# A change to a kernel

A Trainium2 kernel in raw Bass. Each change is traced through the code before it is run; then its result is given, and at the end why.

## The inputs

The reference program's inputs, by name, type and shape:

~~~text
x: float32 [8, 128, 256]
ctx_512: float32 [8, 128, 64]
L0_attn_in_proj_w: float32 [1024, 256]
L0_attn_conv_w: float32 [512, 4]
L0_attn_x_proj_w: float32 [160, 512]
L0_attn_dt_proj_w: float32 [512, 128]
L0_attn_dt_proj_b: float32 [512]
L0_attn_A_log: float32 [512, 16]
L0_attn_D: float32 [512]
L0_attn_out_proj_w: float32 [256, 512]
L0_xattn_Wq: float32 [2048, 256]
L0_xattn_w_kc_q: float32 [16, 128, 192]
L0_xattn_w_kc_kv: float32 [16, 128, 64]
L0_xattn_W_qr: float32 [16, 192, 64]
L0_xattn_W_kr: float32 [16, 64, 64]
L0_xattn_Wo: float32 [256, 2048]
L0_ffn_w_up: float32 [512, 256]
L0_ffn_w_down: float32 [256, 512]
~~~

## The kernel

This version passes the check below. Parts that the changes do not touch are left out, as marked.

~~~python
from contextlib import ExitStack
import numpy as np
import concourse.bass as bass
from concourse import mybir
F32 = mybir.dt.float32
BF16 = mybir.dt.bfloat16
ALU = mybir.AluOpType
ACT = mybir.ActivationFunctionType
AX = mybir.AxisListType
P = 128
T = 8
DM = 256
DI = 512
NST = 16
CONV = 4
RANK = 128
NH = 16
DQ = 192
HQ = DQ // 2
DC = 64
FF = 512
TOK = T * P
KM = DM // P
CI = DI // P
SG = 8
SN = NST // SG
NA = 4
RING = 4
G = 4
HG = NH // G
QC = HG * HQ // P
LN_EPS = 1e-5
Q_EPS = 1e-5
QB = 127.0
ROUND = 1.5 * 2.0 ** 23
# ... lines 36 to 38 left out
def need(eng, sem, count):
    if isinstance(count, int) and count <= 0:
        return
    eng.wait_ge(sem, count)
def decoder_layer(nc, x_fm, x_rows, wx, wz, conv_w, w_xp, w_dt, b_dt, a_log, d_skip, w_out,
                  w_q, w_kcq, w_qr, w_kr, w_kckv, w_o, ctx_kv, w_up, w_dn,
                  ident_c, rope_q, rope_kv, had, out, zs_dram, ud_dram, x1_dram):
    with ExitStack() as stack:
        def sb(name, shape, dt=F32):
            return stack.enter_context(nc.sbuf_tensor(name, shape, dt))
        def sem(name):
            return stack.enter_context(nc.semaphore(name))
        ps = stack.enter_context(nc.psum_tensor("ps", [P, 8, 512], F32))
        Mw = sb("Mw", [P, KM, 2, NH * HQ])
        Nw = sb("Nw", [P, G, 2, 4, P])
        Pw = sb("Pw", [P, NH // 2, DM])
        ident = sb("ident", [P, P])
        identb = sb("identb", [P, P], BF16)
# ... lines 57 to 59 left out
        kv_eo = sb("kv_eo", [P, T, 2, P])
        kv_rows = sb("kv_rows", [P, T, DC])
        x1T = sb("x1T", [P, KM, TOK])
# ... lines 63 to 65 left out
        reg_c = sb("reg_c", [P, 8192])
        diag = sb("diag", [P, RING, SN, P])
        yT = sb("yT", [P, CI, P])
        x_t = sb("x_t", [P, DM])
        zs_t = sb("zs_t", [P, DI])
        ud_t = sb("ud_t", [P, DI])
        xpre = sb("xpre", [P, DM])
        x1 = sb("x1", [P, DM])
        bc = sb("bc", [P, T, 2 * NST])
        convw_s = sb("convw_s", [P, CI, CONV])
        bdt_s = sb("bdt_s", [P, CI])
        dsk_s = sb("dsk_s", [P, CI])
        rkv_s = sb("rkv_s", [P, 2, DC])
# ... lines 79 to 97 left out
        U = reg_b[:, 0:4096].rearrange("p (c n) -> p c n", c=CI)
        E = reg_b[:, 4096:8192].rearrange("p (c n) -> p c n", c=CI)
        RX = reg_b[:, 8192:12288].rearrange("p (c n) -> p c n", c=CI)
        xT = reg_c[:, 0:2048].rearrange("p (k n) -> p k n", k=KM)
        wx_s = reg_c[:, 2048:3072].rearrange("p (k n) -> p k n", k=KM)
        wz_s = reg_c[:, 3072:4096].rearrange("p (k n) -> p k n", k=KM)
        dtr = reg_c[:, 4096:5120]
        wxp_s = reg_c[:, 5120:5760].rearrange("p (c n) -> p c n", c=CI)
        wdt_s = reg_c[:, 5760:6272]
        zs_st = x1T[:, :, :]
        squares = [x1T[:, 0, :], x1T[:, 1, :]] + [
            Pw[:, 4 * i:4 * i + 4, :].rearrange("p a m -> p (a m)") for i in range(2)]
        ud_st = Nw[:, :, :, :, :].rearrange("p g a c n -> p (g a c n)").rearrange(
            "p (c t n) -> p c t n", c=CI, t=T)
        kv_flat = kv_eo[:, :, :, :].rearrange("p t e n -> p (t e n)")
        wup_raw, wdn_raw = kv_flat[:, 0:1024], kv_flat[:, 1024:2048]
        kvdup = diag[:, :, :, :].rearrange("p a n m -> p (a n) m")
        ctx_s = yT[:, :, :].rearrange("p c n -> p (c n)").rearrange("p (t d) -> p t d", t=T)
        Abc = reg_a[:, 0:NST * DI].rearrange("p (n d) -> p n d", n=NST)
        H = reg_b[:, 0:NST * DI].rearrange("p (n d) -> p n d", n=NST)
        dA = reg_b[:, 8192:12288].rearrange("p (b n d) -> p b n d", b=RING, n=SN)
        delta_r = reg_c[:, 0:4096].rearrange("p (t d) -> p t d", t=T)
        du_r = reg_c[:, 4096:8192].rearrange("p (t d) -> p t d", t=T)
# ... lines 121 to 123 left out
        def carve(n):
            off[0] += n
            return reg_b[:, off[0] - n:off[0]]
# ... lines 127 to 146 left out
        ld = {n: sem("ld_" + n) for n in names}
        pe_job = sem("pe_job")
        act_free = sem("act_free")
        dve_free = sem("dve_free")
        tap3 = sem("tap3"); conv_s = sem("conv_s"); silu_s = sem("silu_s");
        abs_s = sem("abs_s"); exp_s = sem("exp_s")
        soft_s = sem("soft_s"); sqr_s = sem("sqr_s"); delta_s = sem("delta_s"); du_s = sem("du_s"); udm_s = sem("udm_s")
        z_out = [sem(f"z_out{i}") for i in range(2)]; ud_out = sem("ud_out")
        kvp = sem("kvp"); kv_ready = sem("kv_ready"); kv_done = sem("kv_done")
        nzero = sem("nzero"); kvzero = sem("kvzero"); cst = sem("cst")
        ffs = sem("ffs"); ffq = sem("ffq"); nw_s = sem("nw_s"); pw_s = sem("pw_s"); mw_s = sem("mw_s")
        abc_s = sem("abc_s"); bc_s = sem("bc_s"); tok_s = sem("tok_s")
# ... lines 159 to 171 left out
        t9m = sem("t9m"); t9e = sem("t9e"); t10m = sem("t10m"); q2c = sem("q2c"); q2_s = sem("q2_s")
        t11m = sem("t11m"); t11e = sem("t11e"); t12m = sem("t12m"); ln3 = sem("ln3"); rs3 = sem("rs3")
        x3_s = sem("x3_s"); out_s = sem("out_s"); deq_s = sem("deq_s"); lev_s = sem("lev_s"); lev2_s = sem("lev2_s"); xh_s = sem("xh_s")
        jobs = [("X", c) for c in range(CI)] + [("Z", p) for p in range(T // 2)]
        jobs += [("BC", 0), ("DTR", 0)] + [("DT", c) for c in range(CI)]
        jobs += [("M", p) for p in range(NH // 2)] + [("FF", 0)]
        jobs += [(k, c) for c in range(CI) for k in ("TDELTA", "TDU", "TUD")]
        jobs += [("N", c) for c in range(QC)] + [("P", q) for q in range(2)] + [("KV", 0)]
        by_act = ("Z", "DTR", "DT", "TDELTA", "TDU", "TUD")
        pos = {job: j for j, job in enumerate(jobs)}
        freed = {}
        tally = {"act": 0, "dve": 0}
        for kind, c in jobs:
            who = "act" if kind in by_act else "dve"
            tally[who] += 1
            freed[(kind, c)] = (who, tally[who])
        def pair(job):
            return ps[:, 2 * (pos[job] % 4):2 * (pos[job] % 4) + 2, :]
        def flat(job):
            return pair(job).rearrange("p a n -> p (a n)")
        block = stack.enter_context(nc.Block())
        @block.sync
        def _(sp):
            sp.dma_start(xT, x_fm).then_inc(ld["xT"], 16)
            sp.dma_start(wx_s, wx).then_inc(ld["wx"], 16)
            sp.dma_start(wz_s, wz).then_inc(ld["wz"], 16)
            sp.dma_start(convw_s[:, :, :], conv_w).then_inc(ld["small1"], 16)
            sp.dma_start(bdt_s[:, :], b_dt).then_inc(ld["small1"], 16)
            sp.dma_start(dsk_s[:, :], d_skip).then_inc(ld["small1"], 16)
            sp.dma_start(wxp_s, w_xp).then_inc(ld["xp"], 16)
            sp.dma_start(wdt_s, w_dt).then_inc(ld["xp"], 16)
            sp.dma_start(ident[:, :], ident_c).then_inc(ld["consts"], 16)
            sp.dma_start(wq_s, w_q).then_inc(ld["a1"], 16)
            sp.dma_start(kcq_s, w_kcq).then_inc(ld["a1"], 16)
            sp.dma_start(wup_raw, w_up).then_inc(ld["ffw"], 16)
            sp.dma_start(wdn_raw, w_dn).then_inc(ld["ffw"], 16)
            sp.dma_start(ctx_s, ctx_kv).then_inc(ld["ctx"], 16)
            sp.dma_start(rkv_s[:, :, :], rope_kv).then_inc(ld["ctx"], 16)
            sp.dma_start(w_out_s[:, :, :], w_out).then_inc(ld["wout"], 16)
            for p in range(T // 2):
                sp.wait_ge(act_free, freed[("Z", p)][1])
                sp.dma_start(zs_dram[2 * p:2 * p + 2].rearrange("t b d -> b t d"),
                             zs_st[:, p % 2, :].rearrange("p (t d) -> p t d", t=2)).then_inc(z_out[p % 2], 16)
            sp.wait_ge(pe_job, pos[("M", NH // 2 - 1)] + 1)
            sp.dma_start(wo_s, w_o).then_inc(ld["a2"], 16)
            sp.dma_start(kckv_s, w_kckv).then_inc(ld["a2"], 16)
            sp.dma_start(wqr_s, w_qr).then_inc(ld["a2"], 16)
            sp.dma_start(wkr_s, w_kr).then_inc(ld["a2"], 16)
            for c in range(CI):
                sp.wait_ge(act_free, freed[("TUD", c)][1])
                sp.dma_start(ud_dram[:, :, c * P:(c + 1) * P].rearrange("t b d -> b t d"),
                             ud_st[:, c]).then_inc(ud_out, 16)
            sp.wait_ge(pe_job, pos[("P", 1)] + 1)
            for g in range(NST // NA):
                sp.dma_start(Abc[:, g * NA:(g + 1) * NA, :],
                             a_log[g * NA:(g + 1) * NA].rearrange("n d -> (n d)").partition_broadcast(P)
                             ).then_inc(ld[f"abc{g}"], 16)
            for o in z_out:
                sp.wait_ge(o, 16 * (T // 4))
            sp.wait_ge(ud_out, 16 * CI)
            def stage(t):
                need(sp, y_s, SG * t)
                sp.dma_start(ud_t[:, :], ud_dram[t]).then_inc(st_u, 16)
                need(sp, yTm, t)
                sp.dma_start(zs_t[:, :], zs_dram[t]).then_inc(st_z, 16)
                need(sp, op_s, t)
                sp.dma_start(x_t[:, :], x_rows[t]).then_inc(st_x, 16)
            def store_x1(t):
                sp.wait_ge(x1_s, t + 1)
                sp.dma_start(x1_dram[t], x1[:, :]).then_inc(x1_out, 16)
# ... lines 242 to 250 left out
            def stage_x1(t):
                need(sp, ln2, 4 * t - 3)
                if isinstance(t, int) and t == 0:
                    sp.wait_ge(xa_s, 1)
                sp.dma_start(x1r, x1_dram[t]).then_inc(st_x1, 16)
            def store(t):
                sp.wait_ge(x3_s, t + 1)
                sp.dma_start(out[t], x3).then_inc(out_s, 16)
# ... lines 259 to 265 left out
        def _(pe):
            def mm(o, l, r, start=True, stop=True):
                return pe.matmul(o, l, r, start=start, stop=stop)
            waited = set()
            def once(s, n):
                if (s.name, n) not in waited:
                    waited.add((s.name, n))
                    pe.wait_ge(s, n)
            for j, job in enumerate(jobs):
# ... lines 275 to 318 left out
                elif kind == "FF":
                    pe.wait_ge(ffs, 2)
                    pe.wait_ge(cst, 2)
                    last = mm(of[:, 0:2], ones[:, :], fsum)
                elif kind in ("TDELTA", "TDU", "TUD"):
                    once(ld["consts"], 16)
                    s, src = {"TDELTA": (delta_s, RX), "TDU": (du_s, E), "TUD": (udm_s, U)}[kind]
                    pe.wait_ge(s, c + 1)
                    for t in range(T):
                        last = pe.transpose(of[:, t * P:(t + 1) * P], src[:, c, t * P:(t + 1) * P],
# ... lines 329 to 348 left out
            for job in jobs[-4:]:
                who, n = freed[job]
                pe.wait_ge(act_free if who == "act" else dve_free, n)
            pe.wait_ge(ld["wout"], 16)
            Y = ps[:, 0, :]
            def state_sum(t, g):
                if g == 0:
                    need(pe, y2_s, t)
                pe.wait_ge(diag_s, SG * t + g + 1)
                pe.wait_ge(h_s, SG * t + g + 1)
                for n in range(SN):
                    last = mm(Y, diag[:, g % RING, n, :], H[:, g * SN + n, :],
                              g == 0 and n == 0, False)
                if g == SG - 1:
                    pe.wait_ge(st_u, 16 * (t + 1))
                    last = mm(Y, ident[:, :], ud_t[:, :], False, True)
                last.then_inc(y_s, 1)
            def turn_y(t):
                pe.wait_ge(y2_s, t + 1)
                for c in range(CI):
                    last = pe.transpose(ps[:, 1, c * P:(c + 1) * P], zs_t[:, c * P:(c + 1) * P], ident[:, :])
                last.then_inc(yTm, 1)
            def out_proj(t):
                pe.wait_ge(st_x, 16 * (t + 1))
                need(pe, x1_s, t)
                mm(ps[:, 2, 0:DM], ident[:, :], x_t[:, :], True, False)
                pe.wait_ge(yTe, t + 1)
                for c in range(CI):
                    last = mm(ps[:, 2, 0:DM], yT[:, c, :], w_out_s[:, c, :], False, c == CI - 1)
                last.then_inc(op_s, 1)
            def turn_x1(t):
                pe.wait_ge(x1_s, t + 1)
                for k in range(KM):
                    last = pe.transpose(ps[:, 3, k * P:(k + 1) * P], x1[:, k * P:(k + 1) * P], ident[:, :])
                last.then_inc(x1Tm, 1)
# ... lines 384 to 396 left out
            def project(t, g):
                k = G * t + g
                if g == 0:
                    pe.wait_ge(x1Te, t + 1)
                need(pe, ropem, k)
                for ab in range(2):
                    for c in range(QC):
                        col = (QC * g + c) * P
                        for kk in range(KM):
                            last = mm(ps[:, ab, c * P:(c + 1) * P], Mw[:, kk, ab, col:col + P],
                                      x1T[:, kk, bass.ts(t, P)], kk == 0, kk == KM - 1)
                last.then_inc(xa_s, 1)
            def to_latent(k, g):
                pe.wait_ge(radd, k + 1)
                need(pe, qev, k)
                for i in range(2):
                    parts = [(ab, i + c, 2 * i + c) for ab in range(2) for c in range(2)]
                    for n, (ab, c, tile) in enumerate(parts):
                        last = mm(ps[:, 2, i * P:(i + 1) * P], Nw[:, g, ab, tile, :], rq[:, g % 2, ab, c, :],
                                  n == 0, n == 3)
                last.then_inc(qmm, 1)
            def scores(k, t, g):
                pe.wait_ge(qev, k + 1)
                need(pe, pexp, k)
                for i in range(2):
                    last = mm(ps[:, 3, i * 256:(i + 1) * 256], qk[:, g % 2, i, :],
                              kv_eo[:, bass.ds(t, 1), :, :].rearrange("p t e n -> p (t e n)"))
                last.then_inc(smm, 1)
            def turn_prob(k, g):
                pe.wait_ge(pexp, k + 1)
                need(pe, pte, k)
                for h in range(HG):
                    last = pe.transpose(ps[:, 4, h * P:(h + 1) * P], prob[:, g % 2, h, :], ident[:, :])
                last.then_inc(ptm, 1)
            def context(k, t, g):
                pe.wait_ge(pte, k + 1)
                need(pe, nrm, k)
                for h in range(HG):
                    last = mm(ps[:, 5, h * DC:(h + 1) * DC], probT[:, g % 2, h, :],
                              kv_rows[:, bass.ds(t, 1), :].rearrange("p t d -> p (t d)"))
                last.then_inc(cxm, 1)
            def turn_ctx(k, g):
                pe.wait_ge(nrm, k + 1)
                need(pe, cte, k)
                for i in range(2):
                    last = pe.transpose(ps[:, 7, i * P:(i + 1) * P],
                                        ctxn[:, g % 2, 2 * i:2 * i + 2, :].rearrange("p h d -> p (h d)"),
                                        ident[:, :])
                last.then_inc(ctm, 1)
            tail = ps[:, 6, :]
            tail16 = tail.bitcast(BF16)
            def merge_heads(t):
                pe.wait_ge(cte, G * t + G)
                need(pe, ln3, 4 * t - 3)
                for i in range(NH // 2):
                    last = mm(tail[:, 0:DM], ctxT[:, i, :], Pw[:, i, :], i == 0, i == NH // 2 - 1)
                last.then_inc(om, 1)
# ... lines 454 to 496 left out
            def slots(t, proj, merge, ff, lag=True):
                for g in range(G):
                    k = G * t + g
                    places = [{2: 5, 4: 6}, {1: 7, 2: 8}, {0: 9, 3: 10}, {2: 11, 3: 12}][g]
                    def ffn_at(place):
                        if ff and place in places:
                            ffn(t - 2, places[place])
# ... lines 504 to 520 left out
                    if merge and g == 3:
                        merge_heads(t - 1)
            pe.wait_ge(cst, 3)
            pe.wait_ge(ld_had, 16)
            slots(0, True, False, False, lag=False)
# ... lines 526 to 531 left out
        def _(act):
            def take(job):
                act.wait_ge(pe_job, pos[job] + 1)
            act.wait_ge(ld["small1"], 48)
            for c in range(CI):
                take(("X", c))
                act.activation(U[:, c, :], flat(("X", c)), ACT.Copy,
                               scale=convw_s[:, c, CONV - 1:CONV]).then_inc(tap3, 1)
            for c in range(CI):
                act.wait_ge(dve_free, freed[("X", c)][1])
                act.activation(U[:, c, :], U[:, c, :], ACT.Silu).then_inc(silu_s, 1)
            for p in range(T // 2):
                take(("Z", p))
                if p >= 2:
                    act.wait_ge(z_out[p % 2], 16)
                act.activation(zs_st[:, p % 2, :], flat(("Z", p)), ACT.Silu).then_inc(act_free, 1)
            take(("DTR", 0))
            act.activation(dtr, flat(("DTR", 0)), ACT.Copy).then_inc(act_free, 1)
            for c in range(CI):
                take(("DT", c))
                act.activation(E[:, c, :], flat(("DT", c)), ACT.Abs, bias=bdt_s[:, c:c + 1]).then_inc(abs_s, 1)
                act.activation(RX[:, c, :], flat(("DT", c)), ACT.Relu, bias=bdt_s[:, c:c + 1]).then_inc(act_free, 1)
            for c in range(CI):
                act.wait_ge(abs_s, c + 1)
                act.activation(E[:, c, :], E[:, c, :], ACT.Exp, scale=-1.0).then_inc(exp_s, 1)
            for o in z_out:
                act.wait_ge(o, 16 * (T // 4))
            act.wait_ge(cst, 1)
            for c in range(CI):
                act.wait_ge(exp_s, c + 1)
                for i in range(len(LOG1P)):
                    if c >= 1:
                        act.wait_ge(soft_s, 5 * (c - 1) + (5 if i == 0 else i + 1))
                    act.activation(squares[i], E[:, c, :], ACT.Square, bias=shift[:, i:i + 1]).then_inc(sqr_s, 1)
            for c in range(CI):
                dst = slice(c * P, (c + 1) * P)
                take(("TDELTA", c))
                act.activation(delta_r[:, :, dst], flat(("TDELTA", c)).rearrange("p (t n) -> p t n", t=T),
                               ACT.Copy).then_inc(act_free, 1)
                act.wait_ge(du_s, c + 1)
                act.activation(U[:, c, :], U[:, c, :], ACT.Copy, scale=dsk_s[:, c:c + 1]).then_inc(udm_s, 1)
                take(("TDU", c))
                act.activation(du_r[:, :, dst], flat(("TDU", c)).rearrange("p (t n) -> p t n", t=T),
                               ACT.Copy).then_inc(act_free, 1)
                take(("TUD", c))
                act.activation(ud_st[:, c], flat(("TUD", c)).rearrange("p (t n) -> p t n", t=T),
                               ACT.Copy).then_inc(act_free, 1)
            for g in range(NST // NA):
                act.wait_ge(ld[f"abc{g}"], 16)
                v = Abc[:, g * NA:(g + 1) * NA, :]
                act.activation(v, v, ACT.Exp).then_inc(abc_s, 1)
            def decay(t, g):
                act.wait_ge(arg_s, SG * (t - 1) + g + 1)
                v = dA[:, g % RING]
                act.activation(v, v, ACT.Exp, scale=-1.0).then_inc(da_s, 1)
            def diags(t, g):
                need(act, y_s, SG * t + g + 1 - RING)
                act.sem_inc(act_passed, 1)
                for n in range(SN):
                    s = NST + g * SN + n
                    last = act.activation(diag[:, g % RING, n, :], ident[:, :], ACT.Copy,
                                          scale=bc[:, bass.ds(t, 1), s:s + 1].rearrange("p t n -> p (t n)"))
                last.then_inc(diag_s, 1)
            def take_y(t):
                act.wait_ge(yTm, t + 1)
                need(act, op_s, t)
                act.activation(yT[:, :, :].rearrange("p c n -> p (c n)"), ps[:, 1, :], ACT.Copy).then_inc(yTe, 1)
            def take_x1(t):
                act.wait_ge(x1Tm, t + 1)
                act.activation(x1T[:, :, bass.ts(t, P)],
                               ps[:, 3, 0:DM].rearrange("p (k n) -> p k n", k=KM), ACT.Copy).then_inc(x1Te, 1)
            act.wait_ge(dve_free, freed[("KV", 0)][1])
            for g in range(SG):
                diags(0, g)
            with act.Fori(1, T) as t:
                for g in range(SG):
                    decay(t, g)
                    diags(t, g)
# ... lines 610 to 614 left out
            def take_q(k, g):
                act.wait_ge(qmm, k + 1)
                need(act, smm, k - 1)
                act.activation(qk[:, g % 2].rearrange("p i n -> p (i n)"), ps[:, 2, 0:256], ACT.Copy).then_inc(qev, 1)
            def soft(k, g):
                act.wait_ge(mx, k + 1)
                need(act, ptm, k - 1)
                need(act, rcp, k - 1)
                for h in range(HG):
                    last = act.activation(prob[:, g % 2, h, :], ps[:, 3, h * P:(h + 1) * P], ACT.Exp,
                                          bias=negm[:, g % 2, h:h + 1], accum_out=sums[:, g % 2, h:h + 1])
                last.then_inc(pexp, 1)
            def take_prob(k, g):
                act.wait_ge(ptm, k + 1)
                need(act, cxm, k - 1)
                act.activation(probT[:, g % 2].rearrange("p h n -> p (h n)"), ps[:, 4, :], ACT.Copy).then_inc(pte, 1)
            def take_ctx(k, t, g):
                act.wait_ge(ctm, k + 1)
                if g == 0:
                    need(act, om, t)
                act.activation(ctxT[:, 2 * g:2 * g + 2, :].rearrange("p i n -> p (i n)"), ps[:, 7, 0:256],
                               ACT.Copy).then_inc(cte, 1)
            tail = ps[:, 6, :]
            tail16 = tail.bitcast(BF16)
            def ffn(t, step):
                if step == 5:
                    act.wait_ge(t5m, t + 1)
                    act.activation(x2T.rearrange("p k n -> p (k n)"), tail[:, 0:256], ACT.Copy).then_inc(t5e, 1)
                elif step == 9:
                    act.wait_ge(t9m, t + 1)
# ... lines 645 to 655 left out
                elif step == 11:
                    act.wait_ge(t11m, t + 1)
                    act.activation(qT16.rearrange("p k n -> p (k n)"), tail16[:, 0:512], ACT.Copy).then_inc(t11e, 1)
            def slots(t, proj, ff, lag=True):
                for g in range(G):
# ... lines 661 to 686 left out
        def _(pool):
            for i, (a, _) in enumerate(LOG1P):
                pool.memset(shift[:, i:i + 1], -a)
            pool.memset(neghalf, -0.5).then_inc(cst, 1)
            pool.memset(ones[:, :], 1.0).then_inc(cst, 1)
            pool.wait_ge(ld["ctx"], 32)
            hd = DC // 2
            cos = rkv_s[:, 0:1, :].to_broadcast([P, T, DC])
            pool.tensor_tensor(kv_rows[:, :, :], ctx_s, cos, ALU.mult).then_inc(kvp, 1)
            v = kvdup[:, :, 0:DC]
            pool.tensor_tensor(v[:, :, 0:hd], ctx_s[:, :, hd:DC],
                               rkv_s[:, 1:2, 0:hd].to_broadcast([P, T, hd]), ALU.mult).then_inc(kvp, 1)
            pool.tensor_tensor(v[:, :, hd:DC], ctx_s[:, :, 0:hd],
                               rkv_s[:, 1:2, hd:DC].to_broadcast([P, T, hd]), ALU.mult).then_inc(kvp, 1)
            pool.wait_ge(kvp, 3)
            pool.tensor_tensor(kv_rows[:, :, :], kv_rows[:, :, :], v, ALU.add).then_inc(kvp, 1)
            pool.wait_ge(kvp, 4)
            for e in range(2):
                pool.tensor_copy(kvdup[:, :, e * DC:(e + 1) * DC], kv_rows[:, :, :]).then_inc(kv_ready, 1)
            pool.wait_ge(ld["consts"], 16)
            pool.tensor_copy(identb[:, :], ident[:, :]).then_inc(cst, 1)
            pool.wait_ge(ffq, 2)
            pool.memset(kv_eo[:, :, :, :], 0.0).then_inc(kvzero, 1)
            pool.wait_ge(ud_out, 16 * CI)
            pool.memset(Nw[:, :, :, :, :], 0.0).then_inc(nzero, 1)
            def arg(t, g):
                pool.wait_ge(h_s, SG * t + g + 1 - RING)
                pool.sem_inc(pool_passed, 1)
                pool.tensor_tensor(dA[:, g % RING], delta_r[:, bass.ds(t, 1), :].to_broadcast([P, SN, DI]),
                                   Abc[:, g * SN:(g + 1) * SN, :], ALU.mult).then_inc(arg_s, 1)
            def rstd_of(v, r, s, n, o):
                pool.wait_ge(s, n)
                pool.tensor_tensor(r, v, neghalf, ALU.pow).then_inc(o, 1)
            pool.wait_ge(act_free, freed[("TDELTA", CI - 1)][1])
            pool.wait_ge(abc_s, NST // NA)
            with pool.Fori(1, T) as t:
                for g in range(SG):
                    arg(t, g)
                rstd_of(veps, rstd, ln1, 3 * t, rs1)
            rstd_of(veps, rstd, ln1, 3 * T, rs1)
            def rope_sum(k, g):
                pool.wait_ge(ropem, k + 1)
                need(pool, qmm, k - 1)
                pool.tensor_tensor(rq[:, g % 2].rearrange("p a c n -> p (a c n)"),
                                   pc[:, g % 2].rearrange("p a c n -> p (a c n)"),
                                   psn[:, g % 2].rearrange("p a c n -> p (a c n)"), ALU.add).then_inc(radd, 1)
            def slots(t, proj, merge, ff):
                for g in range(G):
                    if proj:
                        rope_sum(G * t + g, g)
                    if ff and g == 3:
                        rstd_of(veps2, rstd2, ln3, 4 * t - 4, rs3)
                    if merge and g == 3:
                        rstd_of(veps2, rstd2, ln2, 4 * t, rs2)
            slots(0, True, False, False)
            slots(1, True, True, False)
            with pool.Fori(2, T) as t:
                slots(t, True, True, True)
            slots(T, False, True, True)
            slots(T + 1, False, False, True)
        @block.vector
        def _(dve):
            def take(job):
                dve.wait_ge(pe_job, pos[job] + 1)
            n_conv = 0
            for c in range(CI):
# ... lines 753 to 755 left out
                for back in range(1, CONV):
# ... lines 757 to 763 left out
                        dve.wait_ge(conv_s, n_conv)
                    else:
                        ins.then_inc(dve_free, 1)
            take(("BC", 0))
            dve.tensor_copy(bc[:, :, :].rearrange("p t n -> p (t n)"),
                            flat(("BC", 0))[:, 0:T * 2 * NST]).then_inc(dve_free, 1)
            dve.wait_ge(ld["ffw"], 32)
            dve.tensor_reduce(fsum[:, 0:1], wup_raw, AX.X, ALU.add, apply_absolute_value=True).then_inc(ffs, 1)
            dve.tensor_reduce(fsum[:, 1:2], wdn_raw, AX.X, ALU.add, apply_absolute_value=True).then_inc(ffs, 1)
            for p in range(NH // 2):
                take(("M", p))
                for i in range(2):
                    h = 2 * p + i
                    last = dve.tensor_copy(
                        Mw[:, :, :, h * HQ:(h + 1) * HQ],
                        pair(("M", p))[:, i, 0:2 * DQ].rearrange("p (k a j) -> p k a j", k=KM, a=2))
                last.then_inc(dve_free, 1)
            take(("FF", 0))
            dve.tensor_scalar(wsc, flat(("FF", 0))[:, 0:2], 1.0 / (FF * DM), Q_EPS, ALU.mult,
                              ALU.max).then_inc(dve_free, 1)
            dve.wait_ge(dve_free, freed[("FF", 0)][1])
            dve.reciprocal(rws, wsc).then_inc(ffs, 1)
            dve.wait_ge(ffs, 3)
            n = 3
            for i, (raw, dst) in enumerate(((wup_raw, wupq[:, :, :]), (wdn_raw, wdnq[:, :, :]))):
                dve.tensor_scalar(raw, raw, rws[:, i:i + 1], -1.0, ALU.mult, ALU.max).then_inc(ffs, 1)
                dve.wait_ge(ffs, n + 1)
                dve.tensor_scalar(raw, raw, 1.0, ROUND, ALU.min, ALU.add).then_inc(ffs, 1)
                dve.wait_ge(ffs, n + 2)
                dve.tensor_scalar(dst.rearrange("p k n -> p (k n)"), raw, -ROUND, None, ALU.add).then_inc(ffq, 1)
                n += 2
            for c in range(CI):
                acc = squares[0]
                for i, (_, b) in enumerate(LOG1P):
                    dve.wait_ge(sqr_s, len(LOG1P) * c + i + 1)
                    if i == 0:
                        dve.tensor_scalar(acc, acc, b * b, LOG1P_LEAD, ALU.add, ALU.mult).then_inc(soft_s, 1)
                    else:
                        dve.scalar_tensor_tensor(acc, squares[i], b * b, acc, ALU.add, ALU.mult).then_inc(soft_s, 1)
                    dve.wait_ge(soft_s, 5 * c + i + 1)
                dve.tensor_tensor(E[:, c, :], E[:, c, :], acc, ALU.mult).then_inc(soft_s, 1)
                dve.wait_ge(soft_s, 5 * c + 5)
                dve.wait_ge(act_free, freed[("DT", c)][1])
                dve.tensor_tensor(RX[:, c, :], RX[:, c, :], E[:, c, :], ALU.add).then_inc(delta_s, 1)
                dve.wait_ge(delta_s, c + 1)
                dve.tensor_tensor(E[:, c, :], RX[:, c, :], U[:, c, :], ALU.mult).then_inc(du_s, 1)
            dve.wait_ge(nzero, 1)
            nv = Nw[:, :, :, :, :].rearrange("p g a c n -> p (g a) c n")
            lo, hi = slice(0, DC), slice(DC, P)
# ... lines 813 to 815 left out
            for c in range(QC):
                take(("N", c))
                src = flat(("N", c)).rearrange("p (x n) -> p x n", n=P)
                for (p0, p1), tile, dst, frm in pieces[c]:
                    last = dve.tensor_copy(nv[p0:p1, :, tile, dst], src[p0:p1, :, frm])
                last.then_inc(dve_free, 1)
            for q in range(2):
                take(("P", q))
                dve.tensor_copy(Pw[:, 4 * q:4 * q + 4, :].rearrange("p a m -> p (a m)"),
                                flat(("P", q))).then_inc(dve_free, 1)
            take(("KV", 0))
            dve.wait_ge(kvzero, 1)
            src = flat(("KV", 0)).rearrange("p (t n) -> p t n", t=T)
            dve.tensor_copy(kv_eo[0:DC, :, 0, :], src[0:DC])
            dve.tensor_copy(kv_eo[DC:P, :, 1, :], src[DC:P]).then_inc(dve_free, 1)
            dve.wait_ge(dve_free, freed[("KV", 0)][1])
            dve.wait_ge(act_free, freed[("TUD", CI - 1)][1])
            def state_decay(t, g):
                k = SG * (t - 1) + g
                dve.wait_ge(da_s, k + 1)
                dve.tensor_tensor(dA[:, g % RING], dA[:, g % RING], H[:, g * SN:(g + 1) * SN, :],
                                  ALU.mult).then_inc(dah_s, 1)
            def state_add(t, g):
                first = isinstance(t, int) and t == 0
# ... lines 840 to 853 left out
            def gate(t):
                dve.wait_ge(y_s, SG * t + SG)
                dve.wait_ge(st_z, 16 * (t + 1))
                dve.tensor_tensor(zs_t[:, :], ps[:, 0, :], zs_t[:, :], ALU.mult).then_inc(y2_s, 1)
            def center(chain, start, xin, st, ag, ve):
                dve.bn_stats(st, xin).then_inc(chain, 1)
                dve.wait_ge(chain, start + 1)
                dve.sem_inc(dve_passed, 1)
                dve.bn_aggr(ag, st).then_inc(chain, 1)
                dve.wait_ge(chain, start + 2)
                dve.tensor_scalar(ve, ag[:, 1:2], LN_EPS, None, ALU.add).then_inc(chain, 1)
            def norm1_stats(t):
                dve.wait_ge(op_s, t + 1)
                center(ln1, 3 * t, ps[:, 2, 0:DM], stats, aggr, veps)
            def norm1(t):
                dve.wait_ge(rs1, t + 1)
                need(dve, x1_out, 16 * t)
                need(dve, x1Tm, t)
                dve.tensor_scalar(x1[:, :], ps[:, 2, 0:DM], aggr[:, 0:1], rstd, ALU.subtract,
                                  ALU.mult).then_inc(x1_s, 1)
# ... lines 874 to 890 left out
            def rope(k, g):
                dve.wait_ge(xa_s, k + 1)
                need(dve, radd, k - 1)
                v = ps[:, 0:2, 0:QC * P].rearrange("p a (c n) -> p a c n", c=QC)
                dve.tensor_tensor(pc[:, g % 2], v, ropeq_s[:, 0], ALU.mult)
                dve.tensor_tensor(psn[:, g % 2, ::-1], v, ropeq_s[:, 1], ALU.mult).then_inc(ropem, 1)
            def row_max(k, g):
                dve.wait_ge(smm, k + 1)
                need(dve, pexp, k - 1)
                dve.tensor_reduce(negm[:, g % 2], ps[:, 3, :].rearrange("p (h n) -> p h n", h=HG), AX.X,
                                  ALU.max, negate=True).then_inc(mx, 1)
            def normalize(k, g):
                dve.wait_ge(cxm, k + 1)
                dve.reciprocal(rsum, sums[:, g % 2]).then_inc(rcp, 1)
                dve.wait_ge(rcp, k + 1)
                need(dve, ctm, k - 1)
                dve.tensor_tensor(ctxn[:, g % 2], ps[:, 5, 0:256].rearrange("p (h d) -> p h d", h=HG),
                                  rsum.unsqueeze(2).to_broadcast([P, HG, DC]), ALU.mult).then_inc(nrm, 1)
# ... lines 909 to 956 left out
            def norm3(t):
                dve.wait_ge(ln3, 4 * t + 1)
                center(ln3, 4 * t + 1, xpre2, stats2, aggr2, veps2)
                dve.wait_ge(rs3, t + 1)
                need(dve, out_s, 16 * t)
                dve.tensor_scalar(x3, xpre2, aggr2[:, 0:1], rstd2, ALU.subtract, ALU.mult).then_inc(x3_s, 1)
# ... lines 963 to 984 left out
def _rope_tables(length, dim):
    inv = (np.float32(1.0) / np.power(np.float32(10000.0), np.arange(0, dim, 2, dtype=np.float32)
                                      / np.float32(dim))).astype(np.float32)
    f = np.arange(length, dtype=np.float32)[:, None] * inv[None, :]
    return (np.repeat(np.sin(f), 2, axis=-1).astype(np.float32),
            np.repeat(np.cos(f), 2, axis=-1).astype(np.float32))
def _hadamard(n):
    h = np.ones((1, 1), np.float32)
    while h.shape[0] < n:
        h = np.block([[h, h], [h, -h]])
    return h.astype(np.float32)
def _tiles(a):
    k, n = a.shape
    return np.ascontiguousarray(a.reshape(k // P, P, n).transpose(1, 0, 2))
# ... lines 999 to 1012 left out
def kernel(**inputs):
# ... lines 1014 to 1024 left out
        "wz": _tiles(w_in[DI:].T),
# ... lines 1026 to 1039 left out
        "w_up": c(_tiles(a["L0_ffn_w_up"].T).reshape(P, -1)),
        "w_dn": c(_tiles(a["L0_ffn_w_down"].T).reshape(P, -1)),
# ... lines 1042 to 1044 left out
    args = [nc.dram_tensor(n, v.shape, F32, kind="ExternalInput").ap() for n, v in arrays.items()]
    args.append(nc.dram_tensor("out", (T, P, DM), F32, kind="ExternalOutput").ap())
    args += [nc.dram_tensor(n, (T, P, w), F32, kind="Internal").ap()
# ... lines 1048 to 1052 left out
~~~

## The check

Each version is built for the chip and then run in the instruction-level simulator with its race detector on. The run must end, and the outputs must be finite and agree with the reference within bounds. A version can fail by a data race, a semaphore race, a deadlock, NaN or inf, wrong values, a read of memory that it has not written, or a refusal by the build. The simulator fills memory that was never written with NaN and refuses most reads of bytes that still belong to an earlier tile.

## Change 1, to the kernel above

~~~diff
--- before.py
+++ after.py
@@ -69,7 +69,6 @@
         x_t = sb("x_t", [P, DM])
         zs_t = sb("zs_t", [P, DI])
         ud_t = sb("ud_t", [P, DI])
-        xpre = sb("xpre", [P, DM])
         x1 = sb("x1", [P, DM])
         bc = sb("bc", [P, T, 2 * NST])
         convw_s = sb("convw_s", [P, CI, CONV])
@@ -103,8 +102,9 @@
         wz_s = reg_c[:, 3072:4096].rearrange("p (k n) -> p k n", k=KM)
         dtr = reg_c[:, 4096:5120]
         wxp_s = reg_c[:, 5120:5760].rearrange("p (c n) -> p c n", c=CI)
-        wdt_s = reg_c[:, 5760:6272]
-        zs_st = x1T[:, :, :]
+        zs_st = reg_c[:, 6144:8192].rearrange("p (b n) -> p b n", b=2)
+        wdt_s = zs_t[:, :]
+        diag_d = ud_t[:, :].rearrange("p (c n) -> p c n", c=CI)
         squares = [x1T[:, 0, :], x1T[:, 1, :]] + [
             Pw[:, 4 * i:4 * i + 4, :].rearrange("p a m -> p (a m)") for i in range(2)]
         ud_st = Nw[:, :, :, :, :].rearrange("p g a c n -> p (g a c n)").rearrange(
@@ -150,7 +150,7 @@
         dve_free = sem("dve_free")
         tap3 = sem("tap3"); conv_s = sem("conv_s"); silu_s = sem("silu_s");
         abs_s = sem("abs_s"); exp_s = sem("exp_s")
-        soft_s = sem("soft_s"); sqr_s = sem("sqr_s"); delta_s = sem("delta_s"); du_s = sem("du_s"); udm_s = sem("udm_s")
+        soft_s = sem("soft_s"); sqr_s = sem("sqr_s"); delta_s = sem("delta_s"); du_s = sem("du_s"); diagd_s = sem("diagd_s")
         z_out = [sem(f"z_out{i}") for i in range(2)]; ud_out = sem("ud_out")
         kvp = sem("kvp"); kv_ready = sem("kv_ready"); kv_done = sem("kv_done")
         nzero = sem("nzero"); kvzero = sem("kvzero"); cst = sem("cst")
@@ -172,12 +172,14 @@
         t9m = sem("t9m"); t9e = sem("t9e"); t10m = sem("t10m"); q2c = sem("q2c"); q2_s = sem("q2_s")
         t11m = sem("t11m"); t11e = sem("t11e"); t12m = sem("t12m"); ln3 = sem("ln3"); rs3 = sem("rs3")
         x3_s = sem("x3_s"); out_s = sem("out_s"); deq_s = sem("deq_s"); lev_s = sem("lev_s"); lev2_s = sem("lev2_s"); xh_s = sem("xh_s")
-        jobs = [("X", c) for c in range(CI)] + [("Z", p) for p in range(T // 2)]
-        jobs += [("BC", 0), ("DTR", 0)] + [("DT", c) for c in range(CI)]
-        jobs += [("M", p) for p in range(NH // 2)] + [("FF", 0)]
-        jobs += [(k, c) for c in range(CI) for k in ("TDELTA", "TDU", "TUD")]
-        jobs += [("N", c) for c in range(QC)] + [("P", q) for q in range(2)] + [("KV", 0)]
-        by_act = ("Z", "DTR", "DT", "TDELTA", "TDU", "TUD")
+        def row(kind, *cs):
+            return [(kind, c) for c in cs]
+        def turns(*cs):
+            return [(kind, c) for c in cs for kind in ("TDELTA", "TDU")]
+        jobs = row("X", *range(CI)) + row("Z", *range(T // 2)) + row("FF", 0) + row("M", 0, 1, 2, 3)
+        jobs += row("BC", 0) + row("DTR", 0) + row("DT", *range(CI)) + row("M", 4, 5, 6, 7) + row("KV", 0)
+        jobs += row("UD", *range(CI)) + turns(0, 1) + row("N", *range(QC)) + turns(2) + row("P", 0, 1) + turns(3)
+        by_act = ("Z", "DTR", "DT", "TDELTA", "TDU", "UD")
         pos = {job: j for j, job in enumerate(jobs)}
         freed = {}
         tally = {"act": 0, "dve": 0}
@@ -194,19 +196,19 @@
         def _(sp):
             sp.dma_start(xT, x_fm).then_inc(ld["xT"], 16)
             sp.dma_start(wx_s, wx).then_inc(ld["wx"], 16)
-            sp.dma_start(wz_s, wz).then_inc(ld["wz"], 16)
             sp.dma_start(convw_s[:, :, :], conv_w).then_inc(ld["small1"], 16)
             sp.dma_start(bdt_s[:, :], b_dt).then_inc(ld["small1"], 16)
             sp.dma_start(dsk_s[:, :], d_skip).then_inc(ld["small1"], 16)
+            sp.dma_start(wz_s, wz).then_inc(ld["wz"], 16)
+            sp.dma_start(ident[:, :], ident_c).then_inc(ld["consts"], 16)
             sp.dma_start(wxp_s, w_xp).then_inc(ld["xp"], 16)
             sp.dma_start(wdt_s, w_dt).then_inc(ld["xp"], 16)
-            sp.dma_start(ident[:, :], ident_c).then_inc(ld["consts"], 16)
+            sp.dma_start(ctx_s, ctx_kv).then_inc(ld["ctx"], 16)
+            sp.dma_start(rkv_s[:, :, :], rope_kv).then_inc(ld["ctx"], 16)
+            sp.dma_start(wup_raw, w_up).then_inc(ld["ffw"], 16)
+            sp.dma_start(wdn_raw, w_dn).then_inc(ld["ffw"], 16)
             sp.dma_start(wq_s, w_q).then_inc(ld["a1"], 16)
             sp.dma_start(kcq_s, w_kcq).then_inc(ld["a1"], 16)
-            sp.dma_start(wup_raw, w_up).then_inc(ld["ffw"], 16)
-            sp.dma_start(wdn_raw, w_dn).then_inc(ld["ffw"], 16)
-            sp.dma_start(ctx_s, ctx_kv).then_inc(ld["ctx"], 16)
-            sp.dma_start(rkv_s[:, :, :], rope_kv).then_inc(ld["ctx"], 16)
             sp.dma_start(w_out_s[:, :, :], w_out).then_inc(ld["wout"], 16)
             for p in range(T // 2):
                 sp.wait_ge(act_free, freed[("Z", p)][1])
@@ -218,7 +220,7 @@
             sp.dma_start(wqr_s, w_qr).then_inc(ld["a2"], 16)
             sp.dma_start(wkr_s, w_kr).then_inc(ld["a2"], 16)
             for c in range(CI):
-                sp.wait_ge(act_free, freed[("TUD", c)][1])
+                sp.wait_ge(act_free, freed[("UD", c)][1])
                 sp.dma_start(ud_dram[:, :, c * P:(c + 1) * P].rearrange("t b d -> b t d"),
                              ud_st[:, c]).then_inc(ud_out, 16)
             sp.wait_ge(pe_job, pos[("P", 1)] + 1)
@@ -320,9 +322,13 @@
                     pe.wait_ge(ffs, 2)
                     pe.wait_ge(cst, 2)
                     last = mm(of[:, 0:2], ones[:, :], fsum)
-                elif kind in ("TDELTA", "TDU", "TUD"):
+                elif kind == "UD":
+                    once(diagd_s, CI)
+                    for t in range(T):
+                        last = mm(of[:, t * P:(t + 1) * P], U[:, c, t * P:(t + 1) * P], diag_d[:, c, :])
+                elif kind in ("TDELTA", "TDU"):
                     once(ld["consts"], 16)
-                    s, src = {"TDELTA": (delta_s, RX), "TDU": (du_s, E), "TUD": (udm_s, U)}[kind]
+                    s, src = {"TDELTA": (delta_s, RX), "TDU": (du_s, E)}[kind]
                     pe.wait_ge(s, c + 1)
                     for t in range(T):
                         last = pe.transpose(of[:, t * P:(t + 1) * P], src[:, c, t * P:(t + 1) * P],
@@ -551,35 +557,36 @@
                 take(("DT", c))
                 act.activation(E[:, c, :], flat(("DT", c)), ACT.Abs, bias=bdt_s[:, c:c + 1]).then_inc(abs_s, 1)
                 act.activation(RX[:, c, :], flat(("DT", c)), ACT.Relu, bias=bdt_s[:, c:c + 1]).then_inc(act_free, 1)
-            for c in range(CI):
+            def squares_of(c):
                 act.wait_ge(abs_s, c + 1)
                 act.activation(E[:, c, :], E[:, c, :], ACT.Exp, scale=-1.0).then_inc(exp_s, 1)
-            for o in z_out:
-                act.wait_ge(o, 16 * (T // 4))
-            act.wait_ge(cst, 1)
-            for c in range(CI):
                 act.wait_ge(exp_s, c + 1)
                 for i in range(len(LOG1P)):
                     if c >= 1:
                         act.wait_ge(soft_s, 5 * (c - 1) + (5 if i == 0 else i + 1))
                     act.activation(squares[i], E[:, c, :], ACT.Square, bias=shift[:, i:i + 1]).then_inc(sqr_s, 1)
-            for c in range(CI):
-                dst = slice(c * P, (c + 1) * P)
-                take(("TDELTA", c))
-                act.activation(delta_r[:, :, dst], flat(("TDELTA", c)).rearrange("p (t n) -> p t n", t=T),
+            def turned(kind, c):
+                dst = {"TDELTA": delta_r, "TDU": du_r}.get(kind)
+                dst = ud_st[:, c] if kind == "UD" else dst[:, :, c * P:(c + 1) * P]
+                take((kind, c))
+                act.activation(dst, flat((kind, c)).rearrange("p (t n) -> p t n", t=T),
                                ACT.Copy).then_inc(act_free, 1)
-                act.wait_ge(du_s, c + 1)
-                act.activation(U[:, c, :], U[:, c, :], ACT.Copy, scale=dsk_s[:, c:c + 1]).then_inc(udm_s, 1)
-                take(("TDU", c))
-                act.activation(du_r[:, :, dst], flat(("TDU", c)).rearrange("p (t n) -> p t n", t=T),
-                               ACT.Copy).then_inc(act_free, 1)
-                take(("TUD", c))
-                act.activation(ud_st[:, c], flat(("TUD", c)).rearrange("p (t n) -> p t n", t=T),
-                               ACT.Copy).then_inc(act_free, 1)
-            for g in range(NST // NA):
-                act.wait_ge(ld[f"abc{g}"], 16)
-                v = Abc[:, g * NA:(g + 1) * NA, :]
-                act.activation(v, v, ACT.Exp).then_inc(abc_s, 1)
+            act.wait_ge(cst, 1)
+            squares_of(0)
+            turned("UD", 0)
+            turned("UD", 1)
+            squares_of(1)
+            turned("UD", 2)
+            turned("UD", 3)
+            squares_of(2)
+            for o in z_out:
+                act.wait_ge(o, 16 * (T // 4))
+            turned("TDELTA", 0)
+            turned("TDU", 0)
+            squares_of(3)
+            for c in range(1, CI):
+                turned("TDELTA", c)
+                turned("TDU", c)
             def decay(t, g):
                 act.wait_ge(arg_s, SG * (t - 1) + g + 1)
                 v = dA[:, g % RING]
@@ -603,6 +610,10 @@
             act.wait_ge(dve_free, freed[("KV", 0)][1])
             for g in range(SG):
                 diags(0, g)
+            for g in range(NST // NA):
+                act.wait_ge(ld[f"abc{g}"], 16)
+                v = Abc[:, g * NA:(g + 1) * NA, :]
+                act.activation(v, v, ACT.Exp).then_inc(abc_s, 1)
             with act.Fori(1, T) as t:
                 for g in range(SG):
                     decay(t, g)
@@ -689,6 +700,11 @@
                 pool.memset(shift[:, i:i + 1], -a)
             pool.memset(neghalf, -0.5).then_inc(cst, 1)
             pool.memset(ones[:, :], 1.0).then_inc(cst, 1)
+            pool.wait_ge(ld["consts"], 16)
+            pool.tensor_copy(identb[:, :], ident[:, :]).then_inc(cst, 1)
+            pool.wait_ge(ld["small1"], 48)
+            for c in range(CI):
+                pool.tensor_scalar(diag_d[:, c, :], ident[:, :], dsk_s[:, c:c + 1], None, ALU.mult).then_inc(diagd_s, 1)
             pool.wait_ge(ld["ctx"], 32)
             hd = DC // 2
             cos = rkv_s[:, 0:1, :].to_broadcast([P, T, DC])
@@ -703,12 +719,16 @@
             pool.wait_ge(kvp, 4)
             for e in range(2):
                 pool.tensor_copy(kvdup[:, :, e * DC:(e + 1) * DC], kv_rows[:, :, :]).then_inc(kv_ready, 1)
-            pool.wait_ge(ld["consts"], 16)
-            pool.tensor_copy(identb[:, :], ident[:, :]).then_inc(cst, 1)
             pool.wait_ge(ffq, 2)
             pool.memset(kv_eo[:, :, :, :], 0.0).then_inc(kvzero, 1)
+            def delta_u(c):
+                pool.wait_ge(delta_s, c + 1)
+                pool.tensor_tensor(E[:, c, :], RX[:, c, :], U[:, c, :], ALU.mult).then_inc(du_s, 1)
+            delta_u(0)
+            delta_u(1)
             pool.wait_ge(ud_out, 16 * CI)
             pool.memset(Nw[:, :, :, :, :], 0.0).then_inc(nzero, 1)
+            delta_u(2)
             def arg(t, g):
                 pool.wait_ge(h_s, SG * t + g + 1 - RING)
                 pool.sem_inc(pool_passed, 1)
@@ -764,20 +784,9 @@
                         dve.wait_ge(conv_s, n_conv)
                     else:
                         ins.then_inc(dve_free, 1)
-            take(("BC", 0))
-            dve.tensor_copy(bc[:, :, :].rearrange("p t n -> p (t n)"),
-                            flat(("BC", 0))[:, 0:T * 2 * NST]).then_inc(dve_free, 1)
             dve.wait_ge(ld["ffw"], 32)
             dve.tensor_reduce(fsum[:, 0:1], wup_raw, AX.X, ALU.add, apply_absolute_value=True).then_inc(ffs, 1)
             dve.tensor_reduce(fsum[:, 1:2], wdn_raw, AX.X, ALU.add, apply_absolute_value=True).then_inc(ffs, 1)
-            for p in range(NH // 2):
-                take(("M", p))
-                for i in range(2):
-                    h = 2 * p + i
-                    last = dve.tensor_copy(
-                        Mw[:, :, :, h * HQ:(h + 1) * HQ],
-                        pair(("M", p))[:, i, 0:2 * DQ].rearrange("p (k a j) -> p k a j", k=KM, a=2))
-                last.then_inc(dve_free, 1)
             take(("FF", 0))
             dve.tensor_scalar(wsc, flat(("FF", 0))[:, 0:2], 1.0 / (FF * DM), Q_EPS, ALU.mult,
                               ALU.max).then_inc(dve_free, 1)
@@ -792,7 +801,15 @@
                 dve.wait_ge(ffs, n + 2)
                 dve.tensor_scalar(dst.rearrange("p k n -> p (k n)"), raw, -ROUND, None, ALU.add).then_inc(ffq, 1)
                 n += 2
-            for c in range(CI):
+            def take_query_products(p):
+                take(("M", p))
+                for i in range(2):
+                    h = 2 * p + i
+                    last = dve.tensor_copy(
+                        Mw[:, :, :, h * HQ:(h + 1) * HQ],
+                        pair(("M", p))[:, i, 0:2 * DQ].rearrange("p (k a j) -> p k a j", k=KM, a=2))
+                last.then_inc(dve_free, 1)
+            def softplus(c):
                 acc = squares[0]
                 for i, (_, b) in enumerate(LOG1P):
                     dve.wait_ge(sqr_s, len(LOG1P) * c + i + 1)
@@ -805,8 +822,21 @@
                 dve.wait_ge(soft_s, 5 * c + 5)
                 dve.wait_ge(act_free, freed[("DT", c)][1])
                 dve.tensor_tensor(RX[:, c, :], RX[:, c, :], E[:, c, :], ALU.add).then_inc(delta_s, 1)
-                dve.wait_ge(delta_s, c + 1)
-                dve.tensor_tensor(E[:, c, :], RX[:, c, :], U[:, c, :], ALU.mult).then_inc(du_s, 1)
+            for p in range(4):
+                take_query_products(p)
+            take(("BC", 0))
+            dve.tensor_copy(bc[:, :, :].rearrange("p t n -> p (t n)"),
+                            flat(("BC", 0))[:, 0:T * 2 * NST]).then_inc(dve_free, 1)
+            for p in range(4, NH // 2):
+                take_query_products(p)
+            take(("KV", 0))
+            dve.wait_ge(kvzero, 1)
+            src = flat(("KV", 0)).rearrange("p (t n) -> p t n", t=T)
+            dve.tensor_copy(kv_eo[0:DC, :, 0, :], src[0:DC])
+            dve.tensor_copy(kv_eo[DC:P, :, 1, :], src[DC:P]).then_inc(dve_free, 1)
+            softplus(0)
+            softplus(1)
+            softplus(2)
             dve.wait_ge(nzero, 1)
             nv = Nw[:, :, :, :, :].rearrange("p g a c n -> p (g a) c n")
             lo, hi = slice(0, DC), slice(DC, P)
@@ -819,17 +849,15 @@
                 for (p0, p1), tile, dst, frm in pieces[c]:
                     last = dve.tensor_copy(nv[p0:p1, :, tile, dst], src[p0:p1, :, frm])
                 last.then_inc(dve_free, 1)
+            softplus(3)
+            dve.wait_ge(delta_s, CI)
+            dve.wait_ge(du_s, CI - 1)
+            dve.tensor_tensor(E[:, CI - 1, :], RX[:, CI - 1, :], U[:, CI - 1, :], ALU.mult).then_inc(du_s, 1)
             for q in range(2):
                 take(("P", q))
                 dve.tensor_copy(Pw[:, 4 * q:4 * q + 4, :].rearrange("p a m -> p (a m)"),
                                 flat(("P", q))).then_inc(dve_free, 1)
-            take(("KV", 0))
-            dve.wait_ge(kvzero, 1)
-            src = flat(("KV", 0)).rearrange("p (t n) -> p t n", t=T)
-            dve.tensor_copy(kv_eo[0:DC, :, 0, :], src[0:DC])
-            dve.tensor_copy(kv_eo[DC:P, :, 1, :], src[DC:P]).then_inc(dve_free, 1)
-            dve.wait_ge(dve_free, freed[("KV", 0)][1])
-            dve.wait_ge(act_free, freed[("TUD", CI - 1)][1])
+            dve.wait_ge(act_free, freed[("TDU", CI - 1)][1])
             def state_decay(t, g):
                 k = SG * (t - 1) + g
                 dve.wait_ge(da_s, k + 1)
~~~

### Trace

1. Hunks in order.
   - `xpre` is dropped.
   - `zs_st` moves to `reg_c[:, 6144:8192]`, `wdt_s` to `zs_t`, and a new `diag_d` lies on `ud_t`.
   - `udm_s` becomes `diagd_s`.
   - The job list is reordered and TUD becomes UD, a matmul.
   - SP: load order changes, and the ud stores follow UD.
   - PE: gains a UD branch.
   - ACT: squares and evacuations interleave, and the Abc exponentials follow `diags(0, g)`.
   - Pool: `identb` is earlier, and `diag_d` and `delta_u(0..2)` are new.
   - DVE: M, BC, KV, softplus, N and P are reordered, the fourth du product stays there, and the `dve_free` KV wait goes.

2. Names and space. The only printed mention of `xpre` is its allocation; `norm1` reads `ps[:, 2, 0:DM]`. SBUF use falls. `norm2` is partly left out, so no claim is made on it.

3. Does `zs_st` overlap a live view? `dtr` is 4096:5120, `wxp_s` is 5120:5760, and `zs_st` is 6144:8192 as two blocks of 1024. They are disjoint, and the old `wdt_s` tail (to 6272) has moved away. `du_r` covers 4096:8192, first written by `turned("TDU", 0)`. ACT has by then waited for both `z_out` at 32, which is two stores each. The weight views under `delta_r` and `du_r` belong to jobs before TDELTA 0, and `take` waits for them.

4. `wdt_s` is 512 columns, exactly `zs_t`, loaded under `ld["xp"]`. `diag_d` is 4 x 128 on `ud_t`. Pool writes it after consts and small1 at 48, and PE reads it after `diagd_s` at 4. `stage(0)` overwrites both tiles only after `pe_job` passes P 1, later than every DT and UD. Both new overlays are protected.

5. Job positions: X 0-3, Z 4-7, FF 8, M0-3 9-12, BC 13, DTR 14, DT 15-18, M4-7 19-22, KV 23, UD 24-27, TDELTA0/TDU0 28/29, TDELTA1/TDU1 30/31, N (QC = 3) 32-34, TDELTA2/TDU2 35/36, P 37-38, TDELTA3/TDU3 39/40. DVE frees X, FF, M0-3, BC, M4-7, KV, N, P in that order. ACT frees Z, DTR, DT, UD0-3, then the turned pairs in that order. Both streams match the tallies in `freed`. The per-job reuse wait is in left-out lines; the four pairs point to job j-4.

6. Is there a cycle early on? FF needs `ffs` 2 (DVE after conv) and `cst` 2 (Pool at its start). KV on DVE needs `kvzero`, and Pool needs `ffq` 2, which DVE produced before M0. PE KV needs the Pool copies, which depend on loads alone. This part moves.

7. Is there a cycle in the middle?
   - ACT `squares_of(0)` precedes UD0, so DVE `softplus(0)` gets `sqr_s` 4 after KV.
   - `squares_of(1)` needs `soft_s` 5 and `squares_of(2)` needs 10.
   - Pool `delta_u(0)` and `delta_u(1)` need `delta_s` 1 and 2, then `ud_out` 64 from SP after UD3. UD3 comes before `squares_of(2)` on ACT.
   - SP's wait before those stores is M7 complete, already met.
   - TDELTA0 needs `delta_s` 1, TDU0 `du_s` 1. `squares_of(3)` needs `soft_s` 15 from `softplus(2)`, which precedes DVE's `nzero` wait.

8. Last trips. N2 reuses the pair of TDELTA1, freed after `squares_of(3)`. TDU2 needs `du_s` 3, from Pool after `nzero`, and N0 free. DVE after N runs `softplus(3)`, waits `du_s` 3, writes E[3], then takes P. P0 and P1 reuse N1 and N2, TDELTA3 reuses TDELTA2, and TDU3 gets `du_s` 4. No cycle appears.

9. `du_s` now has two producers. Can a wait be met by the wrong one? Pool gives 1, 2 and 3. DVE increments only after `dve.wait_ge(du_s, CI - 1)`. Thus 4 can only mean the DVE product.

10. E, RX and U across engines. `delta_u(c)` waits `delta_s` c+1, raised by the add that reads E[c] and writes RX[c]. That add waited for DT's `act_free`, which follows the SiLU on ACT, so U is visible too. ACT's last read of E[c] is behind `sqr_s`. U is no longer scaled in place, so removing `udm_s` leaves no writer racing UD.

11. Does UD compute the same thing? With `lhsT = U` block [channel, token] and `rhs = diag_d` [channel, channel], the result is token rows scaled by `d_skip`. The Trainium skill's PSUM page says a first matmul clears bits over the bank and not data, so eight 128-column starts in two banks keep their results.

12. KV now precedes every transpose on PE. If the left-out KV branch has no own consts wait, is `ident` loaded? Pool waits `ld["consts"]` before the copies that raise `kv_ready`, which carries the order. KV's operands look to be `kvdup`; its branch is not printed.

13. Removing `dve.wait_ge(dve_free, KV)` could expose DVE's own read of `bc`. BC (13) must be freed before PE writes job 17 in that pair, and DVE then takes M4 at `pe_job` 20, so a completed chain returns to DVE. The GPSIMD and Vector same-engine hazards do not open here.

14. ACT's wait for KV no longer implies N and P. Its following writes are `diag`, whose `kvdup` contents PE finished reading, from `bc`, earlier than KV. PE waits for the last four jobs, P1 and TDU3 among them, so `dve_free` is at its final value and `act_free` too before banks 0-7 are reused. `Pw` squares are read by `softplus(3)` before the P copies on DVE, with `soft_s` waited.

15. Abc exponentials after `diags(0, 7)`: that needs `y_s` 4, hence `state_sum(0, 0..3)` and first-token `state_add`. `arg` starts at t = 1, after `abc_s` 4. `state_add` is partly left out; the `first` flag suggests no decay at t = 0. RX under `dA` is overwritten after TDELTA3 freed and `h_s` at 5, which follows DVE's read of RX[3]. H over U and E waits `act_free` for TDU3, the last job.

16. New operands: Pool's fp32 `tensor_scalar` and `tensor_tensor` use SBUF only, and GPSIMD is barred from PSUM. `diag_d` is ordinary fp32 moving data of 128 columns.

17. Weighing: no printed fault survives. The riskiest new access is Pool's product into E beside DVE's fourth one, closed by `dve.wait_ge(du_s, CI - 1)` and `pool.wait_ge(delta_s, c + 1)`. Remaining doubt lies in the unprinted PE branches. The forecast is a pass.

Verdict before the run: it passes the check (chance of passing: 85 in 100).

### Result

The version passed the check.

## Why change 1 passed

A near version failed with a semaphore race:

~~~text
SemaphoreRace: DVE (I-2240) increments semaphore 126:du_s from 3 to 4 and is not ordered after PE (I-438)'s wait for it >= 3, which can be met by Pool (I-1957) (incremented it to 3) and also by this update: on hardware the wait may pass after either.
~~~

From that version to this one:

~~~diff
--- before.py
+++ after.py
@@ -852,4 +852,5 @@
             softplus(3)
             dve.wait_ge(delta_s, CI)
+            dve.wait_ge(du_s, CI - 1)
             dve.tensor_tensor(E[:, CI - 1, :], RX[:, CI - 1, :], U[:, CI - 1, :], ALU.mult).then_inc(du_s, 1)
             for q in range(2):
~~~

The fragile place is `du_s`, which now has two producers. Pool's `delta_u(0)`, `delta_u(1)` and `delta_u(2)` raise it to 1, 2 and 3, and DVE forms the fourth product. PE waits for `c + 1`, so its wait for `("TDU", 2)` is 3.

The near version had only `dve.wait_ge(delta_s, CI)` before the fourth product. `nzero` orders DVE after Pool's first two products, but `delta_u(2)` comes after the memset that raises `nzero`. The N jobs that DVE takes lie before TDU 2 and do not imply it either. If DVE incremented first, it could supply the third count, and PE could transpose `E[:, 2, :]` before Pool had written the product. The message names this pair: DVE's increment, and PE's wait for >= 3, which Pool or DVE could meet.

The passing version adds `dve.wait_ge(du_s, CI - 1)`, which is a wait for 3. DVE's increment then follows all three of Pool's, so 3 identifies Pool's third product and 4 identifies DVE's. The rule behind the message: an increment that could meet a wait meant for another must be ordered after that wait, or after the increments that the wait counts. The pass is a simulator result; the chip was not run.

The trace in hindsight. The forecast was right. Step 9 decided it: it quoted `dve.wait_ge(du_s, CI - 1)` and placed DVE's increment after Pool's 1, 2 and 3. It spoke of count 4; the near run's fault concerned count 3, which the same line protects. Step 5's reuse wait and the KV branch in step 12 rested on left-out lines, and step 15 leaned on the `first` flag in `state_add`. The passing run settles those doubts for the simulator only.

To carry over. When part of a loop's products moves to another engine but all of them still increment one semaphore, check that the second producer's own increment is ordered after the first producer's full count, or after the consumer's waits for that count, since a consumer waiting for an intermediate count cannot tell them apart.
